# A change to a kernel

A Trainium2 kernel in raw Bass. Each change is traced through the code before it is run; then its result is given, and at the end why.

## The inputs

From the reference program:

~~~python
kernel_name = 'mk_sandwich_d1_jaxref_r4_2e5e98'
~~~

The reference program's inputs, by name, type and shape:

~~~text
L0_attn_hidden: float32 [8, 512, 256]
L0_attn_norm1_w: float32 [256]
L0_attn_norm2_w: float32 [256]
L0_attn_g_wq: float32 [256, 256]
L0_attn_g_kv_down: float32 [256, 64]
L0_attn_g_k_up: float32 [64, 64]
L0_attn_g_v_up: float32 [64, 64]
L0_attn_g_wo: float32 [256, 256]
L0_attn_l_wq: float32 [256, 256]
L0_attn_l_wk: float32 [256, 64]
L0_attn_l_wv: float32 [256, 64]
L0_attn_l_wo: float32 [256, 256]
L0_ffn_gate_w: float32 [256, 8]
L0_ffn_w1: float32 [8, 256, 1024]
L0_ffn_w2: float32 [8, 1024, 256]
L0_ffn_w3: float32 [8, 256, 1024]
~~~

## The kernel

This version passes the check below. Parts that the changes do not touch are left out, as marked.

~~~python
from contextlib import ExitStack
import concourse.bass as bass
from concourse import mybir
import numpy as np
F32 = mybir.dt.float32
F32R = mybir.dt.float32r
BF16 = mybir.dt.bfloat16
U32 = mybir.dt.uint32
I32 = mybir.dt.int32
ALU = mybir.AluOpType
ACT = mybir.ActivationFunctionType
AX = mybir.AxisListType
P = 128
B, S, D = 8, 512, 256
H, KVH, HD, LAT = 16, 4, 16, 64
WIN = 64
E, F = 8, 1024
TT = S // P
DH = D // P
HPG = H // KVH
NQK = (H + KVH) * HD
NPROJ = NQK + KVH * HD
NTOK = B * S
MT = 256
REG = NTOK + MT
NTILES = 2 * NTOK // MT + E - 1
ROWS = E * REG + E * MT
EPS_LN, EPS_RMS = 1e-5, 1e-6
NEG = -1e30
SCALE = HD ** -0.5
CONST = {}
_at = 0
for _name, _n in (("ident", P), ("before", P), ("ones", P), ("mask0", P), ("mask1", P + WIN),
                  ("cos0", TT * HD), ("sin0", TT * HD), ("cos1", TT * HD), ("sin1", TT * HD),
                  ("expert", E), ("region", E), ("tile", NTILES + 1)):
    CONST[_name] = (_at, _n)
    _at += _n
NCONST = _at
CHUNKS = [[(0, 0, 2, 1), (0, 2, 2, 1), (1, 0, 2, 1), (1, 2, 2, 1), (2, 0, 4, 2), (3, 0, 4, 4)],
          [(0, 0, 4, 2), (1, 0, 4, 2), (2, 0, 4, 2), (3, 0, 4, 4)]]
def width(l, kt):
    return S - kt * P if l == 0 else min(S - kt * P, P + WIN)
NCH = [KVH * len(c) for c in CHUNKS]
UNITS = KVH * TT
def chunks_of(l, u):
    g, kt = divmod(u, TT)
    return [(g * len(CHUNKS[l]) + n, c) for n, c in enumerate(CHUNKS[l]) if c[0] == kt]
def unit_of(l, n):
    g, c = divmod(n, len(CHUNKS[l]))
    return g * TT + CHUNKS[l][c][0]
def order(l, b):
    if l == 0:
        return 0 if isinstance(b, int) and b == 0 else 2 * b - 1
    return 2 * B - 1 if isinstance(b, int) and b == B - 1 else 2 * b + 2
def first_chunk(l, b):
    if l == 0:
        return 0 if isinstance(b, int) and b == 0 else (b - 1) * sum(NCH) + NCH[0]
    if isinstance(b, int) and b == B - 1:
        return NCH[0] + (B - 1) * sum(NCH)
    return b * sum(NCH) + 2 * NCH[0]
class Steps:
    def __init__(self, eng, sem, per_batch, b):
        self.eng, self.sem, self.per_batch = eng, sem, per_batch
        self.base, self.n = b * per_batch, 0
    def did(self, ins):
        ins.then_inc(self.sem, 1)
        self.n += 1
        assert self.n <= self.per_batch
        return ins
    def settle(self):
        self.eng.wait_ge(self.sem, self.base + self.n)
    def end(self):
        assert self.n == self.per_batch, (self.n, self.per_batch)
def spread(ap, dims):
    return bass.AP(ap.tensor, ap.offset, [list(ap.ap[0])] + dims)
def attend(nc, A, dram):
    with ExitStack() as ctx:
        def sb(name, shape, dt=F32):
            return ctx.enter_context(nc.sbuf_tensor(name, shape, dt))
        def pb(name, shape, dt=F32):
            return ctx.enter_context(nc.psum_tensor(name, shape, dt))
# ... lines 82 to 95 left out
        WO = [sb(f"WO{l}", [P, KVH, D]) for l in range(2)]
# ... lines 97 to 101 left out
        Xin = sb("Xin", [P, TT, D])
        Hs = sb("Hs", [P, 4 * TT * D])
        xn = sb("xn", [P, TT, D])
# ... lines 105 to 127 left out
        Xres = sb("Xres", [P, TT, D])
        Ff = sb("Ff", [P, TT, D])
# ... lines 130 to 143 left out
        SC = [pb(f"SC{n}", [P, 1024]) for n in range(2)]
        OP = pb("OP", [P, 512])
        PR = [pb(f"PR{n}", [P, 512]) for n in range(3)]
# ... lines 147 to 158 left out
        x_in, x_used = sem("x_in"), sem("x_used")
# ... lines 160 to 179 left out
        stacked = [[sem(f"stacked{l}_{g}") for g in range(KVH)] for l in two]
# ... lines 181 to 195 left out
        def alone(eng, passed):
            eng.sem_inc(passed, 1)
        def program(eng, half, finish_only_wo):
# ... lines 199 to 203 left out
            with eng.Fori(2, B - 1) as i:
# ... lines 205 to 212 left out
        def hs(b, t0=0, n=TT):
            return Hs[:, bass.ds((b % 4) * (TT * D) + t0 * D, n * D)]
# ... lines 215 to 217 left out
        def _(sp):
            sp.dma_start(const[:, :], dram["const"]).then_inc(A["const_in"], 16)
            for l, w in enumerate(("norm1_w", "norm2_w")):
                sp.dma_start(normw[:, l, :], dram[w].rearrange("(a p) -> p a", p=P),
                             allow_slow_non_contiguous=True).then_inc(nw_in, 16)
            sp.dma_start(down[:, :, :], dram["g_kv_down"].rearrange("(a p) n -> p a n", p=P)).then_inc(ups_in, 16)
            sp.dma_start(up[:, 0:KVH * HD], dram["g_k_up"]).then_inc(ups_in, 16)
            sp.dma_start(up[:, KVH * HD:], dram["g_v_up"]).then_inc(ups_in, 16)
            sp.dma_start(W[0][:, :, 0:D], dram["g_wq"].rearrange("(a p) n -> p a n", p=P)).then_inc(wts_in, 16)
            for w, at in (("l_wq", 0), ("l_wk", D), ("l_wv", NQK)):
                v = dram[w].rearrange("(a p) n -> p a n", p=P)
                sp.dma_start(W[1][:, :, at:at + v.shape[2]], v).then_inc(wts_in, 16)
            sp.dma_start(gate[:, :, :], dram["gate_w"].rearrange("(a p) n -> p a n", p=P)).then_inc(wts_in, 16)
            sp.wait_ge(setup_g, 2)
            for l, w in enumerate(("g_wo", "l_wo")):
                v = dram[w].rearrange("(g h d) n -> h d g n", g=KVH, h=HPG)
                for h in range(HPG):
                    sp.dma_start(WO[l][32 * h:32 * h + HD, :, :], v[h]).then_inc(wts_in, 16)
            def load_x(b):
                sp.dma_start(Xin[:, :, :], dram["x"][bass.ds(b * S, S), :].rearrange("(t p) n -> p t n", p=P)
                             ).then_inc(x_in, 16)
            def half(att, prep, wo, tail, prev):
                if prep is not None:
                    l, b = prep
                    if l == 0:
                        if not (isinstance(b, int) and b == 0):
                            sp.wait_ge(x_used, b)
                        load_x(b)
                if tail is not None:
                    sp.wait_ge(x1_out, tail * 16 + 1)
                    sp.wait_ge(f_ready, tail + 1)
                    sp.dma_start(Xres[:, :, :], dram["x"][bass.ds(tail * S, S), :].rearrange("(t p) n -> p t n", p=P)
                                 ).then_inc(xres_in, 16)
                    sp.wait_ge(x1_ready, tail + 1)
                    sp.dma_start(dram["x1"][bass.ds(tail * S, S), :].rearrange("(t p) n -> p t n", p=P),
                                 Xres[:, :, :]).then_inc(x1_out, 16)
                if prep is not None:
                    l, b = prep
                    if not (isinstance(b, int) and b == 0):
# ... lines 257 to 268 left out
                    if not (isinstance(b, int) and b == 0):
                        sp.wait_ge(exped, first_chunk(l, b - 1) + NCH[l])
                    for g in range(KVH):
                        row = 64 * (g % 2)
                        q = q_stack[l][g]
                        sp.dma_start(QS[l][row:row + 64, g // 2, :].bitcast(F32),
                                     bass.AP(q.tensor, q.offset, [[0, 2], [HPG * S, 2 * HD], [1, HPG * S]])
                                     ).then_inc(stacked[l][g], 16)
                        for part in range(2):
                            k = k_stack[l][part, HD * g:HD * (g + 1)]
                            sp.dma_start(KS[l][row + 32 * part:row + 32 * part + 32, g, :].bitcast(F32),
                                         bass.AP(k.tensor, k.offset, [[0, 2], [S, HD], [1, S]])
                                         ).then_inc(stacked[l][g], 16)
            sp.sem_inc(x1_out, 1)
# ... lines 283 to 285 left out
        def _(pool):
# ... lines 287 to 291 left out
            def half(att, prep, wo, tail, prev):
# ... lines 293 to 298 left out
                if tail is not None:
                    pool.wait_ge(slots_ready, tail + 1)
                    alone(pool, passed_g)
                    for t in range(TT):
                        for k in range(2):
                            c = 2 * t + k
                            nc.gpsimd.indirect_dma_start(
                                dram["xs"], bass.IndirectOffsetOnAxis(ap=slot_u[:, c:c + 1], axis=0),
                                Ff[:, t, :], None).then_inc(scattered, 16)
                    pool.wait_ge(scattered, 16 * 2 * TT * (tail + 1))
                    pool.sem_inc(f_free, 1)
            pool.sem_inc(f_free, 1)
            program(pool, half, lambda l, b: None)
        @block.tensor
        def _(pe):
            mm, tr = nc.tensor.matmul, nc.tensor.transpose
# ... lines 315 to 319 left out
            for a in range(DH):
                mm(PR[2][:, P * a:P * (a + 1)], downT[:, a, :], up[:, :], start=True, stop=True
                   ).then_inc(setup_pe, 1)
            def score_unit(l, b, u, chunk0):
# ... lines 324 to 329 left out
                for n, (_, h0, nh, per) in chunks_of(l, u):
                    if not (isinstance(chunk0, int) and chunk0 + n < 2):
                        pe.wait_ge(exped, chunk0 + n - 1)
                    sc = SC[n % 2]
                    for j in range(0, nh, per):
                        out = spread(sc[:, 512 * (j // per):512 * (j // per) + 1], [[w, per], [1, w]])
                        q = QS[l][:, g // 2, (h0 + j) * S + kt * P:(h0 + j) * S + kt * P + 1]
                        mm(out, KS[l][:, g, kt * P:(kt + 1) * P], spread(q, [[S, per], [1, w]]),
                           start=True, stop=False)
                        out = spread(sc[:, 512 * (j // per):512 * (j // per) + 1], [[w, per], [1, mw]])
                        last = mm(out, ident_b[:, :], spread(mask_b[l][:, 0:1], [[0, per], [1, mw]]),
                                  start=False, stop=True)
                    last.then_inc(scored, 1)
            def pv_unit(l, b, a, u, chunk0):
# ... lines 344 to 347 left out
                if kt == 0 and not (isinstance(a, int) and a == 0 and g == 0):
                    pe.wait_ge(op_read, 4 * a + g)
                if kt == 0 and l == 1:
                    mm(OP[:, :], zeros_b[:, :], spread(ones_b[:, 0:1], [[0, S]]), start=True, stop=False)
                for n, (_, h0, nh, per) in mine:
                    for j in range(nh):
                        h = h0 + j
                        at = 512 * (j // per) + w * (j % per)
                        last = mm(OP[32 * h:32 * h + 32, kt * P:kt * P + w], VA[l][:, kt, g, :],
# ... lines 357 to 359 left out
            def project_out(l, b, u):
                pe.wait_ge(ot_done, 4 * (order(l, b) + 1))
                if l == 0 and not (isinstance(b, int) and b < 2):
                    pe.wait_ge(resid[1], 2 * (b - 1))
                if l == 1:
                    pe.wait_ge(resid[0], 2 * min(b + 2, B) if isinstance(b, int) else 2 * (b + 2))
                for j in range(2):
                    for g in range(KVH):
                        last = mm(PR[u][:, D * j:D * (j + 1)], OT[l][:, g, (2 * u + j) * P:(2 * u + j + 1) * P],
                                  WO[l][:, g, :], start=(g == 0), stop=(g == KVH - 1))
                last.then_inc(wo_done[l], 1)
            def half(att, prep, wo, tail, prev):
                for u in range(UNITS):
# ... lines 373 to 378 left out
                    if prep is not None:
# ... lines 380 to 386 left out
                        if u in AT_PROJ:
                            t = AT_PROJ.index(u)
                            if isinstance(b, int) and b == 0 and t == 0:
# ... lines 390 to 396 left out
                            for f in range(DH):
                                last = mm(bank[:, 0:NPROJ], xT[:, f, t * P:(t + 1) * P], W[l][:, f, :],
# ... lines 399 to 412 left out
                    if tail is not None:
# ... lines 414 to 425 left out
                        if u == AT_LOGITS:
                            pe.wait_ge(ft_dve, b + 1)
                            for t in range(TT):
                                for f in range(DH):
                                    last = mm(PR[2][:, t * E:(t + 1) * E], FT[:, f, t * P:(t + 1) * P],
                                              gate[:, f, :], start=(f == 0), stop=(f == DH - 1))
                            last.then_inc(logits_done, 1)
                        if u == AT_POS:
                            pe.wait_ge(picks_ready, b + 1)
                            for t in range(TT + 1):
                                out = PR[2][:, t * E:(t + 1) * E]
                                for s in range(min(t, TT)):
                                    last = mm(out, ones_b[:, :], ohb[:, s, :], start=(s == 0), stop=(t == TT and s == TT - 1))
                                if t < TT:
                                    last = mm(out, before_b[:, :], ohb[:, t, :], start=(t == 0), stop=True)
# ... lines 441 to 448 left out
        def _(act):
# ... lines 450 to 468 left out
            def half(att, prep, wo, tail, prev):
                for u in range(UNITS):
# ... lines 471 to 473 left out
                    if prep is not None:
# ... lines 475 to 481 left out
                        if u == AT_TR:
                            act.wait_ge(xt_psum[l], 2 * b + 1)
                            nc.scalar.activation(xT[:, 0, :], PR[0][:, :], ACT.Copy).then_inc(xt_act[l], 1)
                        if u in AT_PROJ:
                            t = AT_PROJ.index(u)
                            if isinstance(b, int) and b == 0 and t == 0:
                                act.wait_ge(setup_g, 6)
                            act.wait_ge(proj_done[l], 4 * b + t + 1)
                            nc.scalar.activation(VA[l][:, t, :, 0:HD],
                                                 PR[(2, 0, 1, 2)[t]][:, NQK:NPROJ].rearrange("p (g d) -> p g d", g=KVH),
                                                 ACT.Copy)
# ... lines 493 to 499 left out
                        if u == AT_QKT:
                            if l == 1:
                                act.wait_ge(unstacked[0], UNSTACK * min(b + 2, B) if isinstance(b, int) else UNSTACK * (b + 2))
                            elif isinstance(b, int) and b <= 1:
# ... lines 504 to 507 left out
                            for n in range(3):
# ... lines 509 to 511 left out
                                nc.scalar.activation(o, i, ACT.Copy).then_inc(hi_done[l], 1)
                    if tail is not None:
# ... lines 514 to 517 left out
                        if u == AT_FT[0]:
                            act.wait_ge(ft_psum, 2 * tail + 1)
                            nc.scalar.activation(FT[:, 0, :], PR[2][:, :], ACT.Copy).then_inc(ft_act, 1)
            program(act, half, lambda l, b: None)
        @block.vector
        def _(dve):
# ... lines 524 to 530 left out
            v.tensor_copy(base[:, :], K("region"))
# ... lines 532 to 537 left out
            for a in range(DH):
                v.tensor_scalar(W[0][:, a, 0:D], W[0][:, a, 0:D], normw[:, 0, a:a + 1], None, ALU.mult)
                v.tensor_scalar(W[0][:, a, D:NPROJ], PR[2][:, P * a:P * (a + 1)], normw[:, 0, a:a + 1], None, ALU.mult)
# ... lines 541 to 544 left out
            def norm_stats(l, b, s):
                if l == 0:
                    dve.wait_ge(x_in, 16 * (b + 1))
# ... lines 548 to 567 left out
            def layer_norm_h(b, s):
# ... lines 569 to 572 left out
                for t in range(TT):
                    last = v.tensor_scalar(hs(b, t, 1), Xin[:, t, :], mv[:, t, 0:1], rr[:, t:t + 1],
                                           ALU.subtract, ALU.mult)
                s.did(last)
                s.settle()
                dve.sem_inc(x_used, 1)
                dve.sem_inc(var_ready[0], 1)
            def rms_x(l, b, s):
# ... lines 581 to 585 left out
                dve.sem_inc(xn_ready[l], 1)
# ... lines 587 to 609 left out
            def low_parts(l, b):
                if l == 1:
                    dve.wait_ge(unstacked[0], UNSTACK * min(b + 2, B) if isinstance(b, int) else UNSTACK * (b + 2))
                elif isinstance(b, int) and b <= 1:
# ... lines 614 to 617 left out
                for n in range(3):
# ... lines 619 to 621 left out
                    v.tensor_tensor(o, i, h.bitcast(F32), ALU.subtract).then_inc(lo_done[l], 1)
            def normalise(l, a, g):
                if not (isinstance(a, int) and 4 * a + g == 0):
# ... lines 625 to 653 left out
            def tail_2(b, s):
# ... lines 655 to 657 left out
                for t in range(TT):
                    last = v.tensor_scalar(Ff[:, t, :], hs(b, t, 1), mv2[:, t, 0:1], rr2[:, t:t + 1],
                                           ALU.subtract, ALU.mult)
# ... lines 661 to 664 left out
                dve.sem_inc(x1_ready, 1)
                stats2(b, Xres[:, :, :], s)
            def tail_3(b, s):
                dve.wait_ge(rstd2_ready, 2 * b + 2)
                for t in range(TT):
                    last = v.tensor_scalar(Ff[:, t, :], Xres[:, t, :], mv2[:, t, 0:1], rr2[:, t:t + 1],
                                           ALU.subtract, ALU.mult)
# ... lines 672 to 675 left out
            def tail_5(b, s):
# ... lines 677 to 690 left out
                v.tensor_copy(top2[:, bass.ds(b * (2 * TT), 2 * TT)].rearrange("p (t k) -> p t k", k=2), mx[:, :, 0:2])
                s.did(v.tensor_copy(ixf[:, :, :], ix[:, :, 0:2]))
                s.settle()
                for k in range(2):
                    last = v.tensor_tensor(oh[:, k, :, :], spread(K("expert"), [[0, TT], [1, E]]),
# ... lines 696 to 699 left out
            def tail_6(b, s):
# ... lines 701 to 709 left out
                rows = slot_f[:, bass.ds(b * (2 * TT), 2 * TT)].rearrange("p (t k) -> p t k", k=2)
# ... lines 711 to 715 left out
                v.tensor_copy(slot_u[:, :], slot_f[:, bass.ds(b * (2 * TT), 2 * TT)]).then_inc(slots_ready, 1)
# ... lines 717 to 736 left out
                            rope(l, b, AT_PROJ.index(u))
                        if u == AT_PROJ[-1] + 1:
                            qk_norm(l, b)
                        if u == AT_QKT:
                            low_parts(l, b)
                    if tail is not None:
                        if u == 1:
                            tail_1(tail, ts)
                        if u == 3:
                            tail_2(tail, ts)
                        if u == 5:
                            tail_3(tail, ts)
                        if u == AT_FT[1]:
                            tail_4(tail, ts)
                        if u == AT_LOGITS:
                            tail_5(tail, ts)
                    if wo is not None and u in AT_WO:
                        residual(*wo, AT_WO.index(u))
                    if att is not None and u % TT == 0 and u > 0:
                        normalise(la, a, u // TT - 1)
                    if tail is not None and u == AT_POS:
                        tail_6(tail, ts)
                        ts.end()
                if att is not None:
                    normalise(la, a, KVH - 1)
            def finish(l, b):
                for u in range(2):
                    residual(l, b, u)
            dve.sem_inc(f_ready, 1)
            program(dve, half, finish)
# ... lines 767 to 773 stand in the diff
            return ctx.enter_context(nc.sbuf_tensor(name, shape, dt))
        def pb(name, shape, dt=F32):
            return ctx.enter_context(nc.psum_tensor(name, shape, dt))
        def sem(name):
            return ctx.enter_context(nc.semaphore(name))
        const, counts, slot_f = A["const"], A["counts"], A["slot_f"]
        def K(name):
            at, n = CONST[name]
            return const[:, at:at + n]
        ident = K("ident")
        NT1 = NTILES + 1
        cnt_i = sb("cnt_i", [P, E], I32)
        nt_i = sb("nt_i", [P, E], I32)
        nt = sb("nt", [P, E])
        ends = sb("ends", [P, E])
        past = sb("past", [P, NT1, E])
        of_past = sb("of_past", [P, NT1, E])
        expert_f = sb("expert_f", [P, NT1])
        first_f = sb("first_f", [P, NT1])
# ... lines 793 to 798 stand in the diff
        move, step = sb("move", [P, E]), sb("step", [P, E - 1])
        beyond, moved = sb("beyond", [P, NSLOT, E - 1]), sb("moved", [P, NSLOT])
        zeros = sb("zeros", [P, MT // P, D])
        raw1, raw3 = sb("raw1", [P, DH, F]), sb("raw3", [P, DH, F])
        raw2 = sb("raw2", [P, FC, D])
        hi1, lo1 = sb("hi1", [P, DH, F], F32R), sb("lo1", [P, DH, F], F32R)
        hi3, lo3 = sb("hi3", [P, DH, F], F32R), sb("lo3", [P, DH, F], F32R)
# ... lines 806 to 818 stand in the diff
        y_out = [sem(f"y_out{n}") for n in range(UNROLL)]
        raw_in = [sem(f"raw_in{q}") for q in range(NQ)]
        x_psum, x_hi, x_lo = sem("x_psum"), sem("x_hi"), sem("x_lo")
        w_hi, w_lo = sem("w_hi"), sem("w_lo")
        h_psum, silu_done, gated, h_hi, h_lo = (sem("h_psum"), sem("silu_done"), sem("gated"), sem("h_hi"), sem("h_lo"))
        l2_done, y_read = sem("l2_done"), sem("y_read")
        passed = sem("epassed")
        block = ctx.enter_context(nc.Block())
        def tiles(eng, tile):
            for s in range(UNROLL):
                tile(s, 0, s)
# ... lines 830 to 835 stand in the diff
                    (raw2[:, n, :], hi2[:, n, :], lo2[:, n, :]))
        @block.sync
        def _(sp):
            sp.wait_ge(table_ready, 1)
            for e in range(E):
                at = sp.value_load(pad_i[0:1, e:e + 1], min_val=0, max_val=ROWS - MT)
                sp.dma_start(dram["xs"][bass.ds(at, MT), :].rearrange("(m p) n -> p m n", p=P), zeros[:, :, :]
                             ).then_inc(zeroed, 16)
            for m in range(E):
                r0 = E * REG + m * MT
                sp.dma_start(dram["xs"][r0:r0 + MT, :].rearrange("(m p) n -> p m n", p=P), zeros[:, :, :]
# ... lines 847 to 863 stand in the diff
                sp.sem_inc(passed, 1)
                at = sp.value_load(row_i[0:1, bass.ds(j, 1)], min_val=0, max_val=ROWS - MT)
                sp.dma_start(xg[:, s, :, :], dram["xs"][bass.ds(at, MT), :].rearrange("(m p) n -> p m n", p=P)
                             ).then_inc(x_in[s], 16)
            def store_y(j, r, s):
                sp.wait_ge(y_read, j + 1)
                sp.dma_start(dram["ys"][bass.ds(j * MT, MT), :].rearrange("(m p) n -> p m n", p=P), ys[:, s, :, :]
                             ).then_inc(y_out[s], 16)
            load_weights(0)
            sp.wait_ge(zeroed, 16 * 2 * E)
            load_x(0, 0, 0)
            def tile(j, r, s):
                nxt = (s + 1) % UNROLL
                load_x(j + 1, r if nxt else r + 1, nxt)
                load_weights(j + 1)
                store_y(j, r, s)
            tiles(sp, tile)
            for s in range(UNROLL):
                sp.wait_ge(y_out[s], 16 * (NTILES // UNROLL))
            sp.wait_ge(x_in[NTILES % UNROLL], 16 * (NTILES // UNROLL + 1))
            for q in range(NQ):
                sp.wait_ge(raw_in[q], 48 * (NTILES + 1))
# ... lines 886 to 901 stand in the diff
            def turn_x(j, r, s):
                pe.wait_ge(x_in[s], 16 * (r + 1))
                if not (isinstance(j, int) and j == 0):
                    pe.wait_ge(x_lo, j)
                for m in range(MT // P):
                    for a in range(DH):
                        last = nc.tensor.transpose(XB[:, a * MT + m * P:a * MT + (m + 1) * P],
# ... lines 909 to 921 stand in the diff
                        for p, (w, x) in enumerate(((hi, hx), (hi, lx), (lo, hx))):
                            last = mm(out, w[:, a, c], x[:, s, a, :], start=(a == 0 and p == 0),
# ... lines 924 to 943 stand in the diff
                    if f == 4:
                        nxt = (s + 1) % UNROLL
                        turn_x(j + 1, r if nxt else r + 1, nxt)
            tiles(pe, tile)
            for f in range(FC - LP, FC):
                second(NTILES - 1, (NTILES - 1) % UNROLL, f)
        SPLIT = {4: (0, 1), 6: (1, 1), 0: (2, 0), 2: (3, 0)}
        @block.scalar
# ... lines 952 to 964 stand in the diff
                                     ).then_inc(x_hi, 1)
            def evacuate(j, r, s):
# ... lines 967 to 989 stand in the diff
            tiles(act, tile)
            evacuate(NTILES - 1, NTILES // UNROLL - 1, UNROLL - 1)
        @block.vector
        def _(dve):
            v = nc.vector
            steps = Steps(dve, table_v, 0, 0)
            steps.n, steps.per_batch = 1, 99
            def did(ins):
                steps.did(ins)
                steps.settle()
            did(v.tensor_scalar(cnt_i[:, :], counts[:, :], float(MT - 1), None, ALU.add))
            did(v.tensor_scalar(nt_i[:, :], cnt_i[:, :], MT.bit_length() - 1, None, ALU.arith_shift_right))
            did(v.tensor_copy(nt[:, :], nt_i[:, :]))
            did(v.tensor_copy(ends[:, 0:1], nt[:, 0:1]))
            for e in range(1, E):
                did(v.tensor_tensor(ends[:, e:e + 1], ends[:, e - 1:e], nt[:, e:e + 1], ALU.add))
            tile_no = K("tile")
            did(v.tensor_tensor(past[:, :, :], spread(tile_no[:, 0:1], [[1, NT1], [0, E]]),
                                spread(ends[:, 0:1], [[0, NT1], [1, E]]), ALU.is_ge))
            did(v.tensor_tensor(of_past[:, :, :], past[:, :, :], spread(nt[:, 0:1], [[0, NT1], [1, E]]), ALU.mult))
            did(v.tensor_reduce(expert_f[:, :], past[:, :, :], AX.X, ALU.add))
            did(v.tensor_reduce(first_f[:, :], of_past[:, :, :], AX.X, ALU.add))
            did(v.tensor_tensor(row_f[:, :], tile_no[:, 0:NT1], first_f[:, :], ALU.subtract))
            did(v.tensor_scalar(row_f[:, :], row_f[:, :], float(MT), None, ALU.mult))
            did(v.scalar_tensor_tensor(row_f[:, :], expert_f[:, :], float(REG), row_f[:, :], ALU.mult, ALU.add))
# ... lines 1015 to 1020 stand in the diff
            did(v.tensor_tensor(move[:, :], ends[:, :], nt[:, :], ALU.subtract))
            did(v.tensor_scalar(move[:, :], move[:, :], float(MT), None, ALU.mult))
            did(v.tensor_tensor(move[:, :], move[:, :], K("region"), ALU.subtract))
            did(v.tensor_tensor(step[:, :], move[:, 1:E], move[:, 0:E - 1], ALU.subtract))
            did(v.tensor_tensor(beyond[:, :, :], spread(slot_f[:, 0:1], [[1, NSLOT], [0, E - 1]]),
                                spread(K("region")[:, 1:2], [[0, NSLOT], [1, E - 1]]), ALU.is_ge))
            did(v.tensor_tensor(beyond[:, :, :], beyond[:, :, :], spread(step[:, 0:1], [[0, NSLOT], [1, E - 1]]), ALU.mult))
# ... lines 1028 to 1037 stand in the diff
                                hx[:, s, :, :].bitcast(F32), ALU.subtract).then_inc(x_lo, 1)
            x_low(0, 0)
            split(0, 0)
# ... lines 1041 to 1057 stand in the diff
def combine(nc, A, dram):
    with ExitStack() as ctx:
        def sb(name, shape, dt=F32):
            return ctx.enter_context(nc.sbuf_tensor(name, shape, dt))
        def sem(name):
            return ctx.enter_context(nc.semaphore(name))
        slot_f, top2, eps_ln = A["slot_f"], A["top2"], A["eps_ln"]
        RB = 2
        NG = 2 * TT
        slots = sb("slots", [P, B * NG], U32)
        stage = sb("stage", [P, RB, NG], U32)
        diff = sb("diff", [P, B * TT])
        expd = sb("expd", [P, B * TT])
        den = sb("den", [P, B * TT])
        wt = sb("wt", [P, B * TT, 2])
        got = sb("got", [P, RB, NG, D])
        x1 = sb("x1s", [P, RB, TT, D])
        z = sb("z", [P, RB, TT, D])
        res = sb("res", [P, RB, TT, D])
        wts = sb("wts", [P, RB, NG])
        st = sb("cst", [P, RB, TT, 6])
        mv = sb("cmv", [P, RB, TT, 2])
        lnv = sb("clnv", [P, RB, TT])
        rr = sb("crr", [P, RB, TT])
        setup_v, exp_done = sem("csetup_v"), sem("cexp_done")
        staged = sem("staged")
        gathered = [sem(f"gathered{n}") for n in range(RB)]
        x1_in = [sem(f"x1_in{n}") for n in range(RB)]
        out_done = [sem(f"out_done{n}") for n in range(RB)]
        summed, var_ready, ln_done, rstd_ready, res_ready = (
# ... lines 1088 to 1090 left out
        def batches(eng, batch):
            for n in range(RB):
                batch(n, 0, n)
            with eng.Fori(1, B // RB) as r:
                for n in range(RB):
                    batch(r * RB + n, r, n)
        def rows(name, b):
            return dram[name][bass.ds(b * S, S), :].rearrange("(t p) n -> p t n", p=P)
        @block.sync
        def _(sp):
            def batch(b, r, n):
                if not (isinstance(r, int) and r == 0):
# ... lines 1103 to 1106 left out
        def _(pool):
            def batch(b, r, n):
                if not (isinstance(r, int) and r == 0):
                    pool.wait_ge(gathered[n], 16 * NG * r)
                    pool.wait_ge(summed, b - 1)
                pool.sem_inc(passed, 1)
                nc.gpsimd.tensor_copy(stage[:, n, :], slots[:, bass.ds(b * NG, NG)]).then_inc(staged, 1)
                pool.wait_ge(staged, b + 1)
                pool.sem_inc(passed, 1)
                for c in range(NG):
                    nc.gpsimd.indirect_dma_start(
                        got[:, n, c, :], None, dram["ys"], bass.IndirectOffsetOnAxis(ap=stage[:, n, c:c + 1], axis=0)
# ... lines 1119 to 1122 left out
        def _(act):
# ... lines 1124 to 1137 left out
        def _(dve):
# ... lines 1139 to 1141 left out
            def did(ins):
                steps.did(ins)
                steps.settle()
            did(v.tensor_copy(slots[:, :], slot_f[:, :]))
            t2 = top2[:, :].rearrange("p (t k) -> p t k", k=2)
            did(v.tensor_tensor(diff[:, :], t2[:, :, 1], t2[:, :, 0], ALU.subtract))
# ... lines 1148 to 1152 left out
            def batch(b, r, n):
                s = Steps(dve, chain, 4, b)
                s.did(v.tensor_copy(wts[:, n, :], wflat[:, bass.ds(b * NG, NG)]))
# ... lines 1156 to 1166 left out
                dve.sem_inc(passed, 1)
# ... lines 1168 to 1171 left out
                dve.sem_inc(passed, 1)
# ... lines 1173 to 1176 left out
                if not (isinstance(r, int) and r == 0):
                    dve.wait_ge(out_done[n], 16 * r)
                for t in range(TT):
                    last = v.tensor_scalar(res[:, n, t, :], z[:, n, t, :], mv[:, n, t, 0:1], rr[:, n, t:t + 1],
                                           ALU.subtract, ALU.mult)
# ... lines 1182 to 1186 left out
def sandwich(nc, dram, out):
    for name, rows in (("x1", NTOK), ("xs", ROWS), ("ys", NTILES * MT)):
        dram[name] = nc.dram_tensor(name, [rows, D], F32, kind="Internal").ap()
    dram["out"] = out
    with ExitStack() as ctx:
        def sb(name, shape):
            return ctx.enter_context(nc.sbuf_tensor(name, shape, F32))
        A = {"const": sb("const", [P, NCONST]), "eps_ln": sb("eps_ln", [P, 1]), "eps_rms": sb("eps_rms", [P, 1]),
             "counts": sb("counts", [P, E]), "slot_f": sb("slot_f", [P, 2 * TT * B]), "top2": sb("top2", [P, 2 * TT * B]),
             "const_in": ctx.enter_context(nc.semaphore("const_in")),
             "eps_set": ctx.enter_context(nc.semaphore("eps_set"))}
        attend(nc, A, dram)
        experts(nc, A, dram)
        combine(nc, A, dram)
def constants():
    c = np.zeros((P, NCONST), np.float32)
    def put(name, x):
        at, n = CONST[name]
        c[:, at:at + n] = x
    r = np.arange(P)
    put("ident", np.eye(P, dtype=np.float32))
    put("before", (r[:, None] < r[None, :]).astype(np.float32))
    put("ones", 1.0)
    put("mask0", np.where(r[None, :] >= r[:, None], 0.0, NEG))
    d = np.arange(P + WIN)[None, :] - r[:, None]
    put("mask1", np.where((d >= 0) & (d < WIN), 0.0, NEG))
    for l, turn in enumerate((1e6, 1e4)):
        inv = np.float32(1.0) / np.float32(turn) ** (np.arange(0, HD, 2, dtype=np.float32) / np.float32(HD))
        ang = np.arange(S, dtype=np.float32)[:, None] * inv[None, :].astype(np.float32)
        cos, sin = np.cos(ang), np.sin(ang)
        both = np.stack([cos, cos], -1), np.stack([-sin, sin], -1)
        for name, x in zip((f"cos{l}", f"sin{l}"), both):
            put(name, x.reshape(TT, P, HD).transpose(1, 0, 2).reshape(P, TT * HD))
    put("expert", np.arange(E)[None, :])
    put("region", np.arange(E)[None, :] * REG)
    put("tile", np.arange(NTILES + 1)[None, :])
    return c
_ATTN = ["norm1_w", "norm2_w", "g_wq", "g_kv_down", "g_k_up", "g_v_up", "g_wo", "l_wq", "l_wk", "l_wv", "l_wo"]
def kernel(**inputs):
    import numpy as _np
    import concourse.bacc as _bacc
    from concourse.bass_utils import run_bass_kernel_spmd as _run
    arrays = {"x": _np.asarray(inputs["L0_attn_hidden"]).reshape(NTOK, D), "const": constants()}
    for n in _ATTN:
        arrays[n] = _np.asarray(inputs["L0_attn_" + n])
    arrays["gate_w"] = _np.asarray(inputs["L0_ffn_gate_w"])
    for n in ("w1", "w3"):
        arrays[n] = _np.asarray(inputs["L0_ffn_" + n]).reshape(E * D, F)
    arrays["w2"] = _np.asarray(inputs["L0_ffn_w2"]).reshape(E * F, D)
    arrays = {n: _np.ascontiguousarray(a) for n, a in arrays.items()}
    nc = _bacc.Bacc("TRN2", target_bir_lowering=False, num_devices=1)
    dram = {n: nc.dram_tensor(f"in_{n}", a.shape, F32, kind="ExternalInput").ap() for n, a in arrays.items()}
    out = nc.dram_tensor("out_0", (NTOK, D), F32, kind="ExternalOutput").ap()
    sandwich(nc, dram, out)
    r = _run(nc, [{f"in_{n}": a for n, a in arrays.items()}], core_ids=[0])
    return r.results[0]["out_0"].reshape(B, S, D)
~~~

## The check

Each version is built for the chip and then run in the instruction-level simulator with its race detector on. The run must end, and the outputs must be finite and agree with the reference within bounds. A version can fail by a data race, a semaphore race, a deadlock, NaN or inf, wrong values, a read of memory that it has not written, or a refusal by the build. The simulator fills memory that was never written with NaN and refuses most reads of bytes that still belong to an earlier tile.

## Change 1, to the kernel above

~~~diff
--- before.py
+++ after.py
@@ -767,7 +767,7 @@
             v.tensor_tensor(counts[:, :], base[:, :], K("region"), ALU.subtract)
 NQ, FC = 4, F // P
 UNROLL = 3
-HP, LP = 256, 2
+HP, LP, RING = 256, 3, 4
 def experts(nc, A, dram):
     with ExitStack() as ctx:
         def sb(name, shape, dt=F32):
@@ -793,6 +793,8 @@
         row_f = sb("row_f", [P, NT1])
         row_i = sb("row_i", [P, NT1], I32)
         expert_i = sb("expert_i", [P, NT1], I32)
+        fresh_f = sb("fresh_f", [P, NT1])
+        fresh_i = sb("fresh_i", [P, NT1], I32)
         pad_f = sb("pad_f", [P, E])
         pad_i = sb("pad_i", [P, E], I32)
         NSLOT = 2 * TT * B
@@ -806,13 +808,13 @@
         hi2, lo2 = sb("hi2", [P, FC, D], F32R), sb("lo2", [P, FC, D], F32R)
         xg = sb("xg", [P, UNROLL, MT // P, D])
         hx, lx = sb("hx", [P, UNROLL, DH, MT], F32R), sb("lx", [P, UNROLL, DH, MT], F32R)
-        gate_s = sb("gate_s", [P, 3, MT])
-        prod = sb("prod", [P, 3, MT])
-        hh, lh = sb("hh", [P, 3, MT], F32R), sb("lh", [P, 3, MT], F32R)
+        gate_s = sb("gate_s", [P, RING, MT])
+        prod = sb("prod", [P, RING, MT])
+        hh, lh = sb("hh", [P, RING, MT], F32R), sb("lh", [P, RING, MT], F32R)
         ys = sb("ysb", [P, UNROLL, MT // P, D])
-        HB = [pb(f"HB{n}", [P, 2 * MT]) for n in range(3)]
+        HB = [pb(f"HB{n}", [P, 2 * MT]) for n in range(RING)]
         XB = pb("XB", [P, DH * MT])
-        YB = [[pb(f"YB{n}_{m}", [P, 512]) for m in range(MT // P)] for n in range(2)]
+        YB = [pb(f"YB{n}", [P, MT // P, D]) for n in range(UNROLL)]
         table_v, table_ready = sem("table_v"), sem("table_ready")
         zeroed = sem("zeroed")
         x_in = [sem(f"xg_in{n}") for n in range(UNROLL)]
@@ -830,6 +832,15 @@
             with eng.Fori(1, NTILES // UNROLL) as r:
                 for s in range(UNROLL):
                     tile(r * UNROLL + s, r, s)
+        def where_fresh(eng, j, work, otherwise):
+            if isinstance(j, int) and j == 0:
+                work()
+                return
+            fresh = eng.value_load(fresh_i[0:1, bass.ds(j, 1)], min_val=0, max_val=1)
+            with eng.If(fresh):
+                work()
+            with eng.Else():
+                otherwise()
         def quarter(q):
             c, n = slice(HP * q, HP * (q + 1)), slice(HP // P * q, HP // P * (q + 1))
             return ((raw1[:, :, c], hi1[:, :, c], lo1[:, :, c]), (raw3[:, :, c], hi3[:, :, c], lo3[:, :, c]),
@@ -847,17 +858,18 @@
                              ).then_inc(zeroed, 16)
             def load_weights(j):
                 for q in range(NQ):
-                    c, n = slice(HP * q, HP * (q + 1)), slice(HP * q, HP * (q + 1))
+                    c, n = slice(HP * q, HP * (q + 1)), slice(HP // P * q, HP // P * (q + 1))
                     if not (isinstance(j, int) and j == 0):
                         sp.wait_ge(w_lo, NQ * (j - 1) + q + 1)
                     sp.sem_inc(passed, 1)
-                    e = sp.value_load(expert_i[0:1, bass.ds(j, 1)], min_val=0, max_val=E - 1)
-                    for w, raw in (("w1", raw1), ("w3", raw3)):
-                        sp.dma_start(raw[:, :, c], dram[w][bass.ds(e * D, D), c].rearrange("(a p) n -> p a n", p=P)
-                                     ).then_inc(raw_in[q], 16)
-                    sp.dma_start(raw2[:, HP // P * q:HP // P * (q + 1), :],
-                                 dram["w2"][bass.ds(e * F + HP * q, HP), :].rearrange("(a p) n -> p a n", p=P)
-                                 ).then_inc(raw_in[q], 16)
+                    def load():
+                        e = sp.value_load(expert_i[0:1, bass.ds(j, 1)], min_val=0, max_val=E - 1)
+                        for w, raw in (("w1", raw1), ("w3", raw3)):
+                            sp.dma_start(raw[:, :, c], dram[w][bass.ds(e * D, D), c].rearrange("(a p) n -> p a n", p=P)
+                                         ).then_inc(raw_in[q], 16)
+                        sp.dma_start(raw2[:, n, :], dram["w2"][bass.ds(e * F + HP * q, HP), :]
+                                     .rearrange("(a p) n -> p a n", p=P)).then_inc(raw_in[q], 16)
+                    where_fresh(sp, j, load, lambda: sp.sem_inc(raw_in[q], 48))
             def load_x(j, r, s):
                 if not (isinstance(r, int) and r == 0):
                     sp.wait_ge(x_psum, j - UNROLL + 1)
@@ -886,16 +898,6 @@
         @block.gpsimd
         def _(pool):
             nc.gpsimd.memset(zeros[:, :, :], 0.0).then_inc(table_v, 1)
-            def tile(j, r, s):
-                for f in range(FC):
-                    n = FC * j + f
-                    k = (FC * s + f) % 3
-                    pool.wait_ge(h_hi, n + 1)
-                    if not (isinstance(n, int) and n < 3):
-                        pool.wait_ge(l2_done, n - 2)
-                    nc.gpsimd.tensor_tensor(lh[:, k, :], prod[:, k, :], hh[:, k, :].bitcast(F32), ALU.subtract
-                                            ).then_inc(h_lo, 1)
-            tiles(pool, tile)
         @block.tensor
         def _(pe):
             mm = nc.tensor.matmul
@@ -909,13 +911,13 @@
                                                    xg[:, s, m, a * P:(a + 1) * P], ident)
                 last.then_inc(x_psum, 1)
             def first(j, s, f):
-                n, k, c = FC * j + f, (FC * s + f) % 3, slice(f * P, (f + 1) * P)
+                n, k, c = FC * j + f, f % RING, slice(f * P, (f + 1) * P)
                 if f % 2 == 0:
                     pe.wait_ge(w_lo, NQ * j + f // 2 + 1)
                 if f == 0:
                     pe.wait_ge(x_lo, j + 1)
-                if not (isinstance(n, int) and n < 3):
-                    pe.wait_ge(gated, n - 2)
+                if not (isinstance(n, int) and n < RING):
+                    pe.wait_ge(gated, n - RING + 1)
                 for i, (hi, lo) in enumerate(((hi1, lo1), (hi3, lo3))):
                     out = HB[k][:, i * MT:(i + 1) * MT]
                     for a in range(DH):
@@ -924,20 +926,21 @@
                                       stop=(a == DH - 1 and p == 2))
                 last.then_inc(h_psum, 1)
             def second(j, s, f):
-                n, k = FC * j + f, (FC * s + f) % 3
+                n, k = FC * j + f, f % RING
                 pe.wait_ge(h_lo, n + 1)
                 for m in range(MT // P):
                     for p, (h, w) in enumerate(((hh, hi2), (hh, lo2), (lh, hi2))):
-                        last = mm(YB[0][m][:, 0:D], h[:, k, m * P:(m + 1) * P], w[:, f, :],
-                                  start=(f == 0 and p == 0), stop=(f == FC - 1 and p == 2))
+                        last = mm(YB[s][:, m, :], h[:, k, m * P:(m + 1) * P], w[:, f, :],
+                                  start=(f == 0 and m == 0 and p == 0),
+                                  stop=(f == FC - 1 and m == MT // P - 1 and p == 2))
                 last.then_inc(l2_done, 1)
             turn_x(0, 0, 0)
             def tile(j, r, s):
                 for f in range(FC):
                     first(j, s, f)
                     if f >= LP:
-                        if f == LP and not (isinstance(j, int) and j == 0):
-                            pe.wait_ge(y_read, j)
+                        if f == LP and not (isinstance(r, int) and r == 0):
+                            pe.wait_ge(y_read, j - UNROLL + 1)
                         second(j, s, f - LP)
                     elif not (isinstance(j, int) and j == 0):
                         second(j - 1, (s - 1) % UNROLL, FC - LP + f)
@@ -952,13 +955,14 @@
         def _(act):
             nc.scalar.preload_act_table(ACT.Silu)
             def split(j, q):
-                act.wait_ge(raw_in[q], 48 * (j + 1))
-                if not (isinstance(j, int) and j == 0):
-                    act.wait_ge(l2_done, FC * (j - 1) + 2 * q + 2)
-                parts = quarter(q)
-                for n, (raw, hi, _) in enumerate(parts):
-                    last = nc.scalar.activation(hi, raw, ACT.Copy)
-                last.then_inc(w_hi, 1)
+                def high():
+                    act.wait_ge(raw_in[q], 48 * (j + 1))
+                    if not (isinstance(j, int) and j == 0):
+                        act.wait_ge(l2_done, FC * (j - 1) + 2 * q + 2)
+                    for raw, hi, _ in quarter(q):
+                        last = nc.scalar.activation(hi, raw, ACT.Copy)
+                    last.then_inc(w_hi, 1)
+                where_fresh(act, j, high, lambda: act.sem_inc(w_hi, 1))
             def x_high(j, s):
                 act.wait_ge(x_psum, j + 1)
                 nc.scalar.activation(hx[:, s, :, :], XB[:, :].rearrange("p (a n) -> p a n", a=DH), ACT.Copy
@@ -967,23 +971,21 @@
                 act.wait_ge(l2_done, FC * (j + 1))
                 if not (isinstance(r, int) and r == 0):
                     act.wait_ge(y_out[s], 16 * r)
-                for m in range(MT // P):
-                    last = nc.scalar.activation(ys[:, s, m, :], YB[0][m][:, 0:D], ACT.Copy)
-                last.then_inc(y_read, 1)
+                nc.scalar.activation(ys[:, s, :, :], YB[s][:, :, :], ACT.Copy).then_inc(y_read, 1)
             x_high(0, 0)
             split(0, 0)
             split(0, 1)
             def tile(j, r, s):
                 for f in range(FC):
-                    n, k = FC * j + f, (FC * s + f) % 3
+                    n, k = FC * j + f, f % RING
                     if f in SPLIT:
                         q, ahead = SPLIT[f]
                         split(j + ahead, q)
                     act.wait_ge(h_psum, n + 1)
-                    if not (isinstance(n, int) and n < 3):
-                        act.wait_ge(gated, n - 2)
+                    if not (isinstance(n, int) and n < RING):
+                        act.wait_ge(gated, n - RING + 1)
                     nc.scalar.activation(gate_s[:, k, :], HB[k][:, 0:MT], ACT.Silu).then_inc(silu_done, 1)
-                    if f == 1 and not (isinstance(j, int) and j == 0):
+                    if f == LP and not (isinstance(j, int) and j == 0):
                         evacuate(j - 1, r if s else r - 1, (s - 1) % UNROLL)
                     if f == 4:
                         x_high(j + 1, (s + 1) % UNROLL)
@@ -1015,6 +1017,8 @@
             did(v.tensor_copy(row_i[:, :], row_f[:, :]))
             did(v.tensor_scalar(expert_f[:, :], expert_f[:, :], float(E - 1), None, ALU.min))
             did(v.tensor_copy(expert_i[:, :], expert_f[:, :]))
+            did(v.tensor_tensor(fresh_f[:, 1:NT1], expert_f[:, 1:NT1], expert_f[:, 0:NT1 - 1], ALU.not_equal))
+            did(v.tensor_copy(fresh_i[:, 1:NT1], fresh_f[:, 1:NT1]))
             did(v.tensor_tensor(pad_f[:, :], counts[:, :], K("region"), ALU.add))
             did(v.tensor_copy(pad_i[:, :], pad_f[:, :]))
             dve.sem_inc(table_ready, 1)
@@ -1028,10 +1032,12 @@
             did(v.tensor_reduce(moved[:, :], beyond[:, :, :], AX.X, ALU.add))
             did(v.tensor_tensor(slot_f[:, :], slot_f[:, :], moved[:, :], ALU.add))
             def split(j, q):
-                dve.wait_ge(w_hi, NQ * j + q + 1)
-                for raw, hi, lo in quarter(q):
-                    last = v.tensor_tensor(lo, raw, hi.bitcast(F32), ALU.subtract)
-                last.then_inc(w_lo, 1)
+                def low():
+                    dve.wait_ge(w_hi, NQ * j + q + 1)
+                    for raw, hi, lo in quarter(q):
+                        last = v.tensor_tensor(lo, raw, hi.bitcast(F32), ALU.subtract)
+                    last.then_inc(w_lo, 1)
+                where_fresh(dve, j, low, lambda: dve.sem_inc(w_lo, 1))
             def x_low(j, s):
                 dve.wait_ge(x_hi, j + 1)
                 v.tensor_tensor(lx[:, s, :, :], XB[:, :].rearrange("p (a n) -> p a n", a=DH),
@@ -1041,17 +1047,19 @@
             split(0, 1)
             def tile(j, r, s):
                 for f in range(FC):
-                    n, k = FC * j + f, (FC * s + f) % 3
+                    n, k = FC * j + f, f % RING
                     if f in SPLIT:
                         q, ahead = SPLIT[f]
                         split(j + ahead, q)
                     dve.wait_ge(silu_done, n + 1)
-                    if not (isinstance(n, int) and n < 3):
-                        dve.wait_ge(h_lo, n - 2)
-                        dve.wait_ge(l2_done, n - 2)
+                    if not (isinstance(n, int) and n < RING):
+                        dve.wait_ge(l2_done, n - RING + 1)
                     v.tensor_tensor(prod[:, k, :], gate_s[:, k, :], HB[k][:, MT:2 * MT], ALU.mult).then_inc(gated, 1)
                     dve.wait_ge(gated, n + 1)
                     v.tensor_copy(hh[:, k, :], prod[:, k, :]).then_inc(h_hi, 1)
+                    dve.wait_ge(h_hi, n + 1)
+                    v.tensor_tensor(lh[:, k, :], prod[:, k, :], hh[:, k, :].bitcast(F32), ALU.subtract
+                                    ).then_inc(h_lo, 1)
                     if f == 4:
                         x_low(j + 1, (s + 1) % UNROLL)
             tiles(dve, tile)
~~~

### Trace

1. The hunks, in order.
- Constants: LP goes from 2 to 3; RING = 4 is new.
- `fresh_f`, `fresh_i` [P, NT1] are added.
- `gate_s`, `prod`, `hh`, `lh` go to 4 slots, `HB` to 4 tiles, `YB` to one [P, 2, 256] tile per s.
- `where_fresh`: a loaded flag chooses work or a bare semaphore increment.
- sync: weight loads sit under the flag, else `sem_inc(raw_in[q], 48)`.
- gpsimd: the tile loop goes; `lh` moves to vector.
- tensor: slots `f % RING`, `YB[s]`, one start flag per bank, y_read lag of 3.
- scalar: `split` under the flag, else `act.sem_inc(w_hi, 1)`; one evacuation, at f == LP.
- vector: table of fresh flags; `split` under the flag, else `dve.sem_inc(w_lo, 1)`; `lh` computed here.

2. PSUM space. An HB tile is 512 fp32 = 2 KiB, so four fill four banks. XB is 2 * 256 fp32, one bank. YB is 2 * 256 fp32, three banks. The sum is 8 of 8 banks. SBUF grows by four 1 KiB slots plus two 160-byte rows per partition, which is small.

3. Does the single start flag in YB lose the m = 1 half? At f = 0, m = 0, p = 0 the start clears the written bits of the whole bank and sets those of columns 0..255. The m = 1, p = 0 matmul has no start, finds clear bits on columns 256..511 and overwrites. Later ones add. The Trainium skill's PSUM page describes this idiom for groups on disjoint columns. The half is kept.

4. YB reuse. Tile j uses bank s, last used by tile j - 3. `pe.wait_ge(y_read, j - UNROLL + 1)` at j = 3 asks for 1, the evacuation of tile 0. At j = 38 it asks for 36, that of tile 35. The evacuation waits `l2_done` >= FC * (j + 1), so it follows all eight seconds. Closed by those two waits.

5. Ring slots. n = 8j + f, and 8 is a multiple of 4, so f % 4 equals n % 4. `first` and the Silu wait for gated n - 3, which is the product at n - 4, the last reader of HB and gate_s. Vector waits `l2_done` n - 3 before rewriting prod, hh and lh; that second followed h_lo, hence the `lh` read of prod. The removed gpsimd waits were h_hi n + 1 (now on vector) and l2_done n - 2 (replaced by n - 3 with the deeper ring). `lh`'s operands are in SBUF, legal on vector. Nothing is left open here.

6. Can the new timing deadlock? For a fresh next tile, scalar at f = 4 waits l2_done 8j + 2, i.e. second(j, 1), which tensor issues at f = 4 after first(j, 4); that needs gated 8j + 1 and q = 2 of the present tile. Both come from earlier scalar and vector steps. At f = 6 it needs 8j + 4, second(j, 3), issued at tensor's f = 6. At f = 0 and f = 2 of the next tile, seconds 5 and 7 follow first 0 and 2, whose quarters 0 and 1 are already split. Evacuation at f = 3 needs second(j - 1, 7), issued at f = 2. No cycle appears.

7. Table. `fresh_f[:, 1:NT1]` compares neighbours after the minimum; index 0 is not written, but j = 0 returns before the load. The largest index is 39 with NT1 = 40. Vector settles each step before `sem_inc(table_ready)`. Scalar's first load of the flag, at tile 0, f = 4, follows its wait on raw_in, whose DMAs were issued after table_ready. The read is initialised.

8. Which branches run? There are 8192 picks over 8 experts and tiles of 256 rows; 32 full tiles' worth of rows means some expert must own several tiles. So somewhere tile j is fresh and tile j + 1 is not.

9. raw_in. On a non-fresh tile sync adds 48 after `w_lo` >= NQ * (j - 1) + q + 1. If tile j - 1 was fresh, that w_lo came after vector's low, after scalar's wait for 48 * j. The DMAs of the earlier load have therefore all counted. Ordered.

10. w_lo on vector. Split order is q2 at f = 0, q3 at f = 2, q0 of the next tile at f = 4, q1 at f = 6. After low(j, 3) at f = 2 the vector sequencer meets `dve.wait_ge(gated, n + 1)` on a later product of its own strict FIFO queue. The bare increment at f = 4 comes after that wait, so the low has finished.

11. w_hi on scalar: is there such a self-wait? `last.then_inc(w_hi, 1)` fires when the activation completes. `act.sem_inc(w_hi, 1)` is a sequencer instruction. The Trainium skill's PSUM page states that sequencer instructions wait only for earlier ones to be dispatched, not completed, and that such an increment is no completion signal. The kernel's own code settles first elsewhere, as in `s.settle()` before `dve.sem_inc(x_used, 1)`.

12. Run it with j = 0 fresh and tile 1 not fresh. At f = 2 scalar issues split(0, 3); its activation brings w_hi from 3 to 4. Then it waits h_psum 3 and issues a Silu, then h_psum 4 and a Silu. At f = 4 it loads fresh_i[1] = 0 and increments w_hi.

13. Does h_psum 4 imply that split(0, 3) finished? first(0, 0, 3) needs w_lo 2, from f = 2, i.e. quarters 0 and 1. It has no gated wait, as n < 4. Quarter 3 is needed only at tensor's f = 6. For a later j, scalar's gated wait at f = 3 is 8j, the previous tile's last product, and evacuation's l2_done 8j also concerns tile j - 1. None depends on split(j, 3). Nothing on scalar waits for its own Silu.

14. So the bare increment, meant as count 4j + 5, can take w_hi from 4j + 3 to 4j + 4 while split(j, 3) is still in flight. Vector's `dve.wait_ge(w_hi, NQ * j + q + 1)` with q = 3 asks for exactly 4j + 4. It can be met by either increment, and when met by the wrong one vector reads hi before it is written.

15. Weighing. Slots, banks, flags and cycles close. The one open place is w_hi at each fresh-to-repeated transition. In time the overtaking may be rare, since matmuls lie between, but no semaphore orders the two increments, and a race detector goes by order. The forecast is a semaphore race on w_hi. The remaining doubt is whether the simulator treats the sequencer increment as ordered behind the activation.

Verdict before the run: it fails with a semaphore race (chance of passing: 30 in 100).

### Result

The version failed with a semaphore race.

~~~text
SemaphoreRace: Activation (I-8014) increments semaphore 204:w_hi from 4 to 5 and is not ordered after DVE (I-8812)'s wait for it >= 3, which can be met by Activation (I-7984) (incremented it to 3) and also by this update: on hardware the wait may pass after either.
~~~

## Trying a fix

Steps 11 to 14 found this fault. I-8014 is the bare `act.sem_inc(w_hi, 1)`, here 4 to 5; I-7984 is quarter 2's activation, I-8812 its waiter on vector. The repair must order the bare increment after every earlier `w_hi` increment, hence a scalar wait for NQ * j + q.

~~~diff
--- before.py
+++ after.py
@@ -963,5 +963,8 @@
                         last = nc.scalar.activation(hi, raw, ACT.Copy)
                     last.then_inc(w_hi, 1)
-                where_fresh(act, j, high, lambda: act.sem_inc(w_hi, 1))
+                def keep():
+                    act.wait_ge(w_hi, NQ * j + q)
+                    act.sem_inc(w_hi, 1)
+                where_fresh(act, j, high, keep)
             def x_high(j, s):
                 act.wait_ge(x_psum, j + 1)
~~~

Before split(j, q) exactly NQ * j + q increments of `w_hi` have been issued, all by scalar, so the new wait is satisfiable and places the bare one after the increments that vector's waits count. No cycle is added. Vector's bare `w_lo` already follows a wait on a later product. The remaining risk is a later race that stopping at tile 0 hid, perhaps in `raw_in` or `w_lo`. Chance of passing: 77 in 100.

The patched version passed the check.

The pass confirms that the added order removes the reported race; the patched version was not run on a chip. The patch cures the fault. It gives up scalar's freedom to run past an unfinished split at a repeated tile. The cause's "must order the bare increment after every earlier" one is too strong: order after vector's wait would also do. The pass also bears out that vector's bare `w_lo` needs no wait added.

## Why change 1 failed

The deciding rule is the Trainium skill's PSUM page: a sequencer instruction waits for earlier ones to be dispatched, not completed. Before the change every `w_hi` increment rode on a scalar activation, and scalar's strict FIFO kept them in order. A chip is exposed too: had the bare increment landed before quarter 2's activation finished, DVE could read `hi` before it is written.

The trace in hindsight. The forecast was right. Steps 11 and 12 decided it, with the conclusion of step 13.

Step 13 errs in "Nothing on scalar waits for its own Silu": `act.wait_ge(gated, n - RING + 1)` follows DVE's `silu_done` wait, so it depends on the Silu at n - 4. At f = 3 that is the previous tile's, so the conclusion stands.

Step 14 follows only the wait for 4j + 4 at q = 3. The reported wait is 3, at q = 2; no `h_psum` up to 4 needs that quarter either.

The result settles step 15's doubt about how the simulator orders that increment. Step 10's closing of `w_lo` held: the patched version leaves that branch as it was and passed. No second fault was named.

To carry over. When a branch replaces an engine instruction's completion increment by a bare `sem_inc` on the same semaphore, check, for every earlier wait still open and not only the latest, that something orders the bare one either after that wait or after the completion of the increments that the wait counts. A wait for the count just before the bare increment gives the second order.
